# A change to a kernel

A Trainium2 kernel in raw Bass for eight cores. Each change is traced through the code before it is run; then its result is given, and at the end why.

## The inputs

From the reference program:

~~~python
kernel_name = 'mk_seq_preln_d1_jaxref_1024_325dd4'
def setup_inputs(seed: int = 0):
    np.random.seed(seed)
    _w = jnp.asarray
    def _L0_attn_setup():
        import jax, jax.numpy as jnp
        import numpy as np
        DIM = 1024
        HEADS = 16
        GROUPS = 4
        DIM_HEAD = 64
        INNER = HEADS * DIM_HEAD
        KV_DIM = 2 * DIM_HEAD * GROUPS
        B, N = (4, 2048)
        EPS = 1e-06
        def _layernorm(x, scale, bias, eps=EPS):
            mu = jnp.mean(x, axis=-1, keepdims=True)
            var = jnp.mean(jnp.square(x - mu), axis=-1, keepdims=True)
            return (x - mu) * jax.lax.rsqrt(var + eps) * scale + bias
        key = jax.random.key(seed)
        ks = jax.random.split(key, 10)
        lecun = lambda k, shape: jax.random.normal(k, shape, jnp.float32) * (1.0 / np.sqrt(shape[0]))
        return {'x': jax.random.normal(ks[0], (B, N, DIM), jnp.float32), 'ln_scale': jnp.ones((DIM,), jnp.float32), 'ln_bias': jnp.zeros((DIM,), jnp.float32), 'Wq': lecun(ks[1], (DIM, INNER)), 'Wkv': lecun(ks[2], (DIM, KV_DIM)), 'qn_scale': jnp.ones((DIM_HEAD,), jnp.float32), 'qn_bias': jnp.zeros((DIM_HEAD,), jnp.float32), 'kn_scale': jnp.ones((DIM_HEAD,), jnp.float32), 'kn_bias': jnp.zeros((DIM_HEAD,), jnp.float32), 'Wout': lecun(ks[3], (INNER, DIM))}
    _L0_attn_in = _L0_attn_setup()
    def _L0_ffn_setup():
        import jax, jax.numpy as jnp
        import numpy as np
        EMBED_DIM = 1024
        HIDDEN = 4 * EMBED_DIM
        BATCH, SEQ = (4, 4096)
        EPS = 1e-05
        def _quant_weight(w):
            s = jnp.clip(jnp.mean(jnp.abs(w)), EPS, None)
            wq = jnp.clip(jnp.round(w / s), -1.0, 1.0) * s
            return w + jax.lax.stop_gradient(wq - w)
        def _quant_act(x):
            scale = 127.0 / jnp.clip(jnp.max(jnp.abs(x), axis=-1, keepdims=True), EPS, None)
            xq = jnp.clip(jnp.round(x * scale), -128.0, 127.0) / scale
            return x + jax.lax.stop_gradient(xq - x)
        def _bitlinear(x, w):
            return jnp.einsum('bsi,oi->bso', _quant_act(x), _quant_weight(w))
        key = jax.random.key(seed)
        k1, k2, k3 = jax.random.split(key, 3)
        x = jax.random.normal(k1, (BATCH, SEQ, EMBED_DIM), dtype=jnp.float32)
        w1 = jax.random.normal(k2, (HIDDEN, EMBED_DIM), dtype=jnp.float32) * (1.0 / np.sqrt(EMBED_DIM))
        w2 = jax.random.normal(k3, (EMBED_DIM, HIDDEN), dtype=jnp.float32) * (1.0 / np.sqrt(HIDDEN))
        return {'x': x, 'w1': w1, 'w2': w2}
    _L0_ffn_in = _L0_ffn_setup()
    _d = {
        "L0_attn_x": _L0_attn_in["x"],
        "L0_attn_ln_scale": _L0_attn_in["ln_scale"],
        "L0_attn_ln_bias": _L0_attn_in["ln_bias"],
        "L0_attn_Wq": _L0_attn_in["Wq"],
        "L0_attn_Wkv": _L0_attn_in["Wkv"],
        "L0_attn_qn_scale": _L0_attn_in["qn_scale"],
        "L0_attn_qn_bias": _L0_attn_in["qn_bias"],
        "L0_attn_kn_scale": _L0_attn_in["kn_scale"],
        "L0_attn_kn_bias": _L0_attn_in["kn_bias"],
        "L0_attn_Wout": _L0_attn_in["Wout"],
        "L0_ffn_w1": _L0_ffn_in["w1"],
        "L0_ffn_w2": _L0_ffn_in["w2"],
    }
    _x0 = _d["L0_attn_x"]
    _d["L0_attn_x"] = jax.random.normal(jax.random.fold_in(jax.random.key(seed), 1), (16, 2048, 1024), dtype=_x0.dtype)
    del _x0
    return _d
~~~

## The kernel

This version passes the check below. Parts that the changes do not touch are left out, as marked.

~~~python
import numpy as np
import ml_dtypes
from contextlib import ExitStack
import concourse.bass as bass
import concourse.mybir as mybir
from concourse.bass_utils import run_bass_kernel_spmd
from concourse.alu_op_type import AluOpType as OP
F32 = mybir.dt.float32
BF16 = mybir.dt.bfloat16
F16 = mybir.dt.float16
F8 = mybir.dt.float8e4
AF = mybir.ActivationFunctionType
AX = mybir.AxisListType
NSEQ, N, D, NH, NG, DH, HID = 2, 2048, 1024, 16, 4, 64, 4096
NT = NSEQ * N // 128
NB = NSEQ * N // 512
RND = 1536.0
TABLES = "natural_log_exp_and_others"
SLOTS = {"SG": 6, "SH": 4, "LK": 8, "LX": 4, "LAO": 2, "OUT": 4}
DMA = ("CONST", "SG", "SH", "LK", "LX", "LAO", "AOS", "OUT", "SPL", "LXT", "WRO", "WRQ", "WQS", "WOS")
TILES = {1: (0, 2), 2: (2, 6), 3: (6, 10), 4: (10, 14), 5: (14, 18), 6: (18, 22), 7: (22, 26), 8: (26, 32)}
STAGE = {2: 3, 3: 7, 4: 11, 5: 15, 6: 19}
FIRST = 36
PE_JOBS = ("XT", "KV", "KT", "Q", "QT", "AT", "WO", "YT", "F1", "HT", "F2", "WS")
class Plan:
    def __init__(self):
        self.order = {e: [] for e in ("pe", "act", "dve", "pool", "sp")}
        self.count = {}
        self.value = {}
        self.bank = {}
        self.due = []
        self.now = 0
    def put(self, engine, kind, *ix):
        name = kind + (str(ix[-1] % SLOTS[kind]) if kind in SLOTS else "")
        self.count[name] = self.count.get(name, 0) + 1
        self.value[(kind, *ix)] = (name, self.count[name] * (16 if kind in DMA else 1))
        self.order[engine].append((kind, *ix))
        if kind in PE_JOBS:
            self.bank[(kind, *ix)] = len(self.bank)
    def at(self, delay, engine, kind, *ix):
        self.due.append((self.now + delay, engine, kind, *ix))
    def flush(self, until=None):
        left = []
        for k, (when, *job) in enumerate(self.due):
            if until is not None and tuple(until) in self.value:
                left = left + self.due[k:]
                break
            if when <= self.now or until is not None:
                self.put(*job)
            else:
                left.append((when, *job))
        self.due = left
    def need(self, *job):
        if job not in self.value:
            self.flush(until=job)
        assert job in self.value, job
def make_plan():
    pl = Plan()
    put, at = pl.put, pl.at
    def x_in(b):
        for T in range(4 * b, 4 * b + 4):
            put("sp", "LK", T)
            put("dve", "BN", T)
        put("act", "RX", b)
        if b < 4:
            put("dve", "NM", b)
    def x_norm(b):
        for T in range(4 * b, 4 * b + 4):
            put("act" if b < 4 else "dve", "XN", T)
    def xt(b, j):
        put("pe", "XT", b, j)
        put("act" if b < 4 else "dve", "XTE", b, j)
    def kv(T):
        put("pe", "KV", T)
        put("act", "KVE", T)
        put("pool", "KSQ", T)
        if T % 4:
            put("dve", "KRD", T - 1)
    def k_hat(b):
        if b > 0:
            put("sp", "SPL", b)
        put("dve", "KRD", 4 * b + 3)
        put("act", "RK", b)
        for T in range(4 * b, 4 * b + 4):
            put("pool", "KN", T)
    def kt(b):
        put("pe", "KT", b)
        put("dve", "KTE", b)
    def q(T, h):
        if T >= 2:
            pl.need("QN", T - 2)
        put("pe", "Q", T, h)
        put("dve", "QE", T, h)
        if h == 1:
            put("pool", "QSQ", T)
            at(2, "dve", "QRD", T)
            at(3, "act", "RQ", T)
            at(4, "dve", "QN", T)
    def qt(T):
        pl.need("QN", T)
        put("pe", "QT", T)
        put("dve", "QTE", T)
    def lao(T):
        put("sp", "LAO", T)
    def at_(T):
        put("pe", "AT", T)
        put("dve", "ATE", T)
    def wo(T, h):
        pl.need("LX", T)
        if T and h == 0:
            pl.need("YQ", T - 1)
        put("pe", "WO", T, h)
        put("dve", "WOE", T, h)
        if h == 1:
            put("dve", "BN3", T)
            at(2, "act", "R3", T)
            at(3, "dve", "YQ", T)
    def yt(T):
        pl.need("YQ", T)
        put("pe", "YT", T)
        put("dve", "YTE", T)
    def f1(T, n):
        if T and n == 0:
            pl.need("HQ", T - 1)
        put("pe", "F1", T, n)
        put("dve", "F1E", T, n)
        if n == 7:
            at(1, "act", "GEL", T)
            at(2, "dve", "HQ", T)
    def ht(T, j):
        pl.need("HQ", T)
        put("pe", "HT", T, j)
        put("dve", "HTE", T, j)
    def f2(T, h, k):
        if k == 0:
            put("pe", "F2", T, h)
        else:
            pl.order["pe"].append(("F2+", T, h, k))
        if k == 3:
            put("dve", "F2E", T, h)
            if h == 1:
                put("sp", "OUT", T)
                if T + 4 < NT:
                    at(1, "sp", "LX", T + 4)
    def F1(T):
        return [(2.0, f1, T, n) for n in range(8)]
    def F2(T):
        return [(2.0, f2, T, h, k) for h in (0, 1) for k in range(4)]
    def HT(T):
        return [(0.6, ht, T, j) for j in range(4)]
    def Q(T):
        return [(2.0, q, T, h) for h in (0, 1)]
    def WO(T):
        return [(2.0, wo, T, h) for h in (0, 1)]
    def sg_user(i):
        if i < 2:
            return ("dve", "WKC", i)
        if i < 6:
            return ("pool", "WQC", i - 2)
        if i < 10:
            return ("act", "WOC", i - 6)
        if i < 42:
            return ("act" if i % 2 else "dve", "WA" if i % 2 else "WD", (i - 10) // 16, (i - 10) % 16)
        return ("dve", "WT", 0, i - 42)
    def weights(i):
        if i < 58:
            job = sg_user(i)
            if job[1] == "WQC":
                put("dve", "WQM", job[2])
            put(*job)
            if job[1] == "WQC" and job[2] == 3:
                put("sp", "WQS", 0)
            if job[1] == "WOC" and job[2] == 3:
                put("sp", "WOS", 0)
            if i in (25, 41):
                put("pe", "WS", job[2])
                put("dve", "WSE", job[2])
        else:
            put("dve", "WT", 1, i - 58)
        if 2 <= i < 54:
            put("sp", "SG", i + 4)
        if 55 <= i < 71:
            put("sp", "SH", i - 55)
    put("pool", "ONES", 0)
    x_in(0)
    put("sp", "CONST", 0)
    put("sp", "SG", 0)
    put("sp", "SG", 1)
    x_norm(0)
    put("dve", "BND", 0)
    put("act", "BNA", 0)
    put("dve", "BNE", 0)
    weights(0)
    weights(1)
    x_in(1)
    for i in range(2, 6):
        put("sp", "SG", i)
    for b in range(5):
        for j in range(4):
            if b < 4:
                xt(b, j)
            if j == 1 and b:
                k_hat(b - 1)
        if b < 3:
            x_norm(b + 1)
            x_in(b + 2)
        if b:
            kt(b - 1)
        if b < 4:
            for T in range(4 * b, 4 * b + 4):
                kv(T)
            weights(2 + b)
    for T in range(4):
        for h in (0, 1):
            q(T, h)
        if T > 1:
            qt(T - 2)
        for i in range(3):
            weights(6 + 3 * T + i)
    qt(2)
    qt(3)
    stream = 18
    for p in range(NB + 1):
        jobs = []
        if p == 0:
            for b in range(4, 8):
                jobs += [(0.0, x_norm, b)]
                if b < 7:
                    jobs += [(0.0, x_in, b + 1)]
                jobs += [(0.6, xt, b, 0), (0.6, xt, b, 1)]
                if b > 4:
                    jobs += [(0.0, k_hat, b - 1)]
                jobs += [(0.6, xt, b, 2), (0.6, xt, b, 3)]
                if b > 4:
                    jobs += [(0.6, kt, b - 1)]
                jobs += [(2.0, kv, T) for T in range(4 * b, 4 * b + 4)]
            jobs += [(0.0, k_hat, 7)]
        A = 4 * (p + 1)
# ... lines 239 to 273 left out
        if hold:
            early = sum(j[0] for j in jobs[:hold[0]])
            base, then = early / (FIRST - 4), (total - early - bonus) / (64 - FIRST)
        for k in range(64):
            pl.now += 1
            gelu = any(d[2] == "GEL" and d[0] <= pl.now for d in pl.due)
            pl.flush()
            if hold and k == FIRST:
                jobs.pop(hold[0])
                base, granted = then, spent
            while stream < min(74, 18 + (56 * (64 * p + k)) // (64 + FIRST)):
                weights(stream)
                stream += 1
            granted += base + (bonus if gelu and 0 < p < NB else 0.0)
            mid = spent if 1 < p < NB and k == 0 else (spent + granted) / 2
            last = k == 63
            if p < NB:
# ... lines 291 to 317 left out
    def __init__(self, q, plan, sems):
        self.q, self.plan, self.sems, self.passed = q, plan, sems, {}
    def wait_ge(self, *job):
        name, value = self.plan.value[job]
        if self.passed.get(name, 0) < value:
            self.q.wait_ge(self.sems[name], value)
            self.passed[name] = value
def build_program(detect_races=True):
# ... lines 326 to 329 left out
    x_in = nc.dram_tensor("x", [NSEQ * N, D], F32, kind="ExternalInput").ap()
    wq_in = nc.dram_tensor("wq", [D, D], F32, kind="ExternalInput").ap()
    wkv_in = nc.dram_tensor("wkv", [D, 512], F32, kind="ExternalInput").ap()
    wout_in = nc.dram_tensor("wout", [D, D], F32, kind="ExternalInput").ap()
    w1t_in = nc.dram_tensor("w1t", [D, HID], F32, kind="ExternalInput").ap()
    w2t_in = nc.dram_tensor("w2t", [HID, D], F32, kind="ExternalInput").ap()
    ln2_in = nc.dram_tensor("ln2", [128, 16], F32, kind="ExternalInput").ap()
    qkn_in = nc.dram_tensor("qkn", [128, 4], F32, kind="ExternalInput").ap()
    qkr_in = nc.dram_tensor("qkr", [128, 256], F32, kind="ExternalInput").ap()
    idb_in = nc.dram_tensor("idb", [128, 128], BF16, kind="ExternalInput").ap()
    idh_in = nc.dram_tensor("idh", [128, 128], F16, kind="ExternalInput").ap()
    ones_in = nc.dram_tensor("ones", [128, 128], F32, kind="ExternalInput").ap()
    y_out = nc.dram_tensor("y", [NSEQ * N, D], F32, kind="ExternalOutput").ap()
    scr_x = nc.dram_tensor("scr_x", [NB, 128, 4096], BF16).ap()
    scr_ao = nc.dram_tensor("scr_ao", [NB, 128, 4096], BF16).ap()
    scr_wq = nc.dram_tensor("scr_wq", [128, 8192], BF16).ap()
    scr_wo = nc.dram_tensor("scr_wo", [128, 8192], BF16).ap()
    def sb(name, width, dt):
        return es.enter_context(nc.sbuf_tensor(name, [128, width], dt))[:]
    W1f = sb("W1", 8 * HID, F8)
    W1 = W1f.rearrange("p (c w) -> p c w", w=HID)
    WOB = W1f.bitcast(BF16)[:, 8192:16384]
    W2f = sb("W2", 32 * D, F8)
    W2 = W2f.rearrange("p (c w) -> p c w", w=D)
    WR = sb("WR", 8192, BF16)
    WRc = WR.rearrange("p (c w) -> p c w", w=D)
    K = sb("K", 2 * 2 * N, BF16).rearrange("p (s g n) -> p s g n", s=2, g=2)
    V = sb("V", 2 * 4 * 16 * 65, BF16).rearrange("p (s g k d) -> p s g k d", s=2, g=4, k=16)
    QB = [sb(f"QB{i}", 4096, BF16) for i in range(2)]
    QBc = [a.rearrange("p (c w) -> p c w", w=512) for a in QB]
    WKV = QBc[1]
    Pf = sb("P", 4 * 1024, BF16)
    P = Pf.rearrange("p (k w) -> p k w", w=1024)
    AOf = sb("AO", 4 * 1024, BF16)
    AO = AOf.rearrange("p (t w) -> p t w", w=1024)
    XS = sb("XS", 2 * 1024, F32).rearrange("p (k w) -> p k w", w=1024)
    XSb = XS.rearrange("p k w -> p (k w)").bitcast(BF16)
    AOL = XSb[:, 0:2048].rearrange("p (k w) -> p k w", w=1024)
    AOT = XSb[:, 2048:4096].rearrange("p (k c w) -> p k c w", k=2, c=8)
    XQ = sb("XQ", 1024, F32)
    X2 = sb("X2", 4 * 1024, F32).rearrange("p (k w) -> p k w", w=1024)
    XC = sb("XC", 1024, F32)
    YB = sb("YB", 1024, F32)
    YQ = YB.bitcast(F16)[:, 0:1024]
    YT = YB.bitcast(BF16)[:, 1024:2048].rearrange("p (c w) -> p c w", w=128)
    KR = YB.rearrange("p (k w) -> p k w", w=256)
    KS = XC.rearrange("p (k w) -> p k w", w=256)
    H = sb("H", HID, F32)
    HQ = sb("HQ", HID, F16)
    XN = HQ.bitcast(BF16).rearrange("p (t w) -> p t w", w=1024)
    HT = sb("HT", HID, BF16)
    HTc = HT.rearrange("p (c w) -> p c w", w=128)
    XT = [a.rearrange("p (c w) -> p c w", w=512) for a in (QB[0], HT, Pf, HT, XSb, HT, XSb, HT)]
    SG = [W2f.bitcast(F32)[:, 2048 * k:2048 * k + 2048] for k in range(4)] + \
        [H[:, 2048 * k:2048 * k + 2048] for k in range(2)]
    SH = [SG[4], SG[5], HQ.bitcast(F32), HT.bitcast(F32)]
    XK = [X2[:, k] for k in range(4)] + [W1f.bitcast(F32)[:, 1024 * k:1024 * k + 1024] for k in range(4)]
    QH = sb("QH", 2 * 1024, BF16).rearrange("p (k w) -> p k w", w=1024)
    KH = QH[:, 0].rearrange("p (t w) -> p t w", w=256)
    idb = sb("c_idb", 128, BF16)
    idh = sb("c_idh", 128, F16)
    ones = sb("c_ones", 128, F32)
    ln2 = sb("c_ln2", 16, F32)
    qkn = sb("c_qkn", 4, F32)
    qkr = AOf.bitcast(F32)[:, 0:256]
    cols = {}
    def col(name, width):
        cols[name] = sb("s_" + name, width, F32)
        return cols[name]
    cst = col("cst", 3)
    gtmp = AOf.bitcast(F32)[:, 256:512]
# ... lines 401 to 407 left out
    wsum = col("wsum", 32)
# ... lines 409 to 422 left out
    PS = es.enter_context(nc.psum_tensor("PS", [128, 2 * 1024], F32))[:].rearrange("p (k w) -> p k w", w=1024)
    PV = es.enter_context(nc.psum_tensor("PV", [128, 1024], F32))[:]
    PA = es.enter_context(nc.psum_tensor("PA", [128, 1024], F32))[:]
    PVr = PV.rearrange("p (r w) -> p r w", w=512)
    def bank(dt, *job):
        k = pl.bank[job] % 2
        return PA[:, 512 * k:512 * k + 512] if dt == F32 else \
            PA.bitcast(dt)[:, 1024 * k:1024 * k + 1024]
    CONSUMER = {"XT": "XTE", "KV": "KVE", "KT": "KTE", "Q": "QE", "QT": "QTE", "AT": "ATE", "WO": "WOE",
                "YT": "YTE", "F1": "F1E", "HT": "HTE", "F2": "F2E", "WS": "WSE"}
    by_bank = {n: job for job, n in pl.bank.items()}
    sems = {name: es.enter_context(nc.semaphore("m_" + name)) for name in pl.count}
    vseq = es.enter_context(nc.semaphore("vseq"))
    aseq = es.enter_context(nc.semaphore("aseq"))
    blk = es.enter_context(nc.Block())
    def stages(T):
        return max([2] + [p + 1 for p in STAGE if STAGE[p] + 2 <= T])
    @blk.sync
    def _(q):
        sp = Queue(q, pl, sems)
        for kind, *ix in pl.order["sp"]:
# ... lines 444 to 447 left out
            elif kind == "SG":
                i, = ix
                slot = SG[i % 6]
                if 6 <= i < 8:
                    sp.wait_ge("WKC", i - 6)
                elif 8 <= i < 12:
                    sp.wait_ge("WQC", i - 8)
                elif 12 <= i < 16:
                    sp.wait_ge("WOC", i - 12)
                elif 16 <= i < 48:
                    sp.wait_ge("WA" if i % 2 else "WD", (i - 16) // 16, (i - 16) % 16)
                elif i >= 48:
                    sp.wait_ge("WT", 0, i - 48)
                if i < 2:
                    q.dma_start(out=slot.rearrange("p (c w) -> p c w", w=512),
                                in_=wkv_in[512 * i:512 * i + 512].rearrange("(c p) w -> p c w", p=128)
                                ).then_inc(sems[f"SG{i % 6}"], 16)
                elif i < 10 or 26 <= i < 42:
                    w_in, r = (wq_in, i - 2) if i < 6 else (wout_in, i - 6) if i < 10 else (w2t_in, i - 26)
                    q.dma_start(out=slot.rearrange("p (c w) -> p c w", w=1024),
                                in_=w_in[256 * r:256 * r + 256].rearrange("(c p) w -> p c w", p=128)
                                ).then_inc(sems[f"SG{i % 6}"], 16)
                else:
                    r = (i - 10) % 16
                    q.dma_start(out=slot, in_=w1t_in[128 * (r // 2):128 * (r // 2) + 128,
                                                     2048 * (r % 2):2048 * (r % 2) + 2048]
                                ).then_inc(sems[f"SG{i % 6}"], 16)
            elif kind == "SH":
                r, = ix
                if r >= 4:
# ... lines 478 to 480 left out
                elif r == 2:
                    sp.wait_ge("XT", 7, 3)
                else:
                    sp.wait_ge("SPL", 7)
                    sp.wait_ge("KV", 31)
                q.dma_start(out=SH[r % 4].rearrange("p (c w) -> p c w", w=1024),
                            in_=w2t_in[256 * r:256 * r + 256].rearrange("(c p) w -> p c w", p=128)
                            ).then_inc(sems[f"SH{r % 4}"], 16)
            elif kind == "LK":
                T, = ix
                if T >= 8:
                    sp.wait_ge("XN", T - 8)
                q.dma_start(out=XK[T % 8], in_=x_in[128 * T:128 * T + 128]).then_inc(sems[f"LK{T % 8}"], 16)
            elif kind == "LX":
                T, = ix
                if T >= 4:
                    sp.wait_ge("OUT", T - 4)
                else:
                    sp.wait_ge("XN", 31)
                q.dma_start(out=X2[:, T % 4], in_=x_in[128 * T:128 * T + 128]).then_inc(sems[f"LX{T % 4}"], 16)
            elif kind == "AOS":
                p, = ix
                sp.wait_ge("NRM", 8 * p + 7)
                q.dma_start(out=scr_ao[p], in_=AOf).then_inc(sems["AOS"], 16)
            elif kind == "LAO":
                T, = ix
# ... lines 507 to 509 left out
                    sp.wait_ge("AT", T - 2)
                q.dma_start(out=AOL[:, T % 2], in_=scr_ao[T // 4, :, 1024 * (T % 4):1024 * (T % 4) + 1024]
                            ).then_inc(sems[f"LAO{T % 2}"], 16)
            elif kind == "SPL":
                b, = ix
                sp.wait_ge("XTE", b, 3)
                q.dma_start(out=scr_x[b], in_=(None, HT, Pf, HT, XSb, HT, XSb, HT)[b]).then_inc(sems["SPL"], 16)
            elif kind == "LXT":
                b, = ix
                sp.wait_ge("SPL", b)
                if b == 1:
                    sp.wait_ge("KV", 31)
                else:
                    sp.wait_ge("S", 128 * (b - 1) - 1)
                q.dma_start(out=QB[b % 2], in_=scr_x[b]).then_inc(sems["LXT"], 16)
            elif kind == "WQS":
                sp.wait_ge("WQC", 3)
# ... lines 527 to 540 left out
            elif kind == "OUT":
                T, = ix
                sp.wait_ge("F2E", T, 1)
                q.dma_start(out=y_out[128 * T:128 * T + 128], in_=X2[:, T % 4]).then_inc(sems[f"OUT{T % 4}"], 16)
        for T in range(NT - 4, NT):
            sp.wait_ge("OUT", T)
    @blk.tensor
    def _(q):
        pe = Queue(q, pl, sems)
        def free(kind, *ix):
            n = pl.bank[(kind, *ix)]
            if n >= 2:
                was, *wix = by_bank[n - 2]
                pe.wait_ge(CONSUMER[was], *wix)
        q.wait_ge(sems["CONST"], 96)
        for kind, *ix in pl.order["pe"]:
            if kind == "S":
# ... lines 558 to 563 left out
                pe.wait_ge("QTE", 4 * p + 3)
                pe.wait_ge("KTE", 4 * s + kt // 4)
                for r in (0, 1):
                    ins = q.matmul(out=PS[:, i % 2, 512 * r:512 * r + 512],
# ... lines 568 to 570 left out
            elif kind == "PV":
# ... lines 572 to 575 left out
                pe.wait_ge("EXP", i)
                pe.wait_ge("KVE", 16 * s + kt)
                pe.wait_ge("ONES", 0)
                if kt == 0 and u:
# ... lines 580 to 587 left out
            elif kind == "XT":
                b, j = ix
                free("XT", b, j)
                pe.wait_ge("XN", 4 * b + 3)
                o = bank(BF16, "XT", b, j)
                for c in (0, 1):
# ... lines 594 to 597 left out
            elif kind == "KV":
                T, = ix
# ... lines 600 to 609 left out
            elif kind == "KT":
# ... lines 611 to 614 left out
                for pr in (0, 1):
                    for t in range(4):
                        ins = q.transpose(out=o[:, 512 * pr + 128 * t:512 * pr + 128 * t + 128],
                                          in_=KH[:, t, 128 * pr:128 * pr + 128], identity=idb)
                ins.then_inc(sems["KT"], 1)
            elif kind == "Q":
                T, h = ix
# ... lines 622 to 636 left out
            elif kind == "QT":
                T, = ix
# ... lines 639 to 641 left out
                for c in range(8):
                    ins = q.transpose(out=o[:, 128 * c:128 * c + 128], in_=QH[:, T % 2, 128 * c:128 * c + 128],
                                      identity=idb)
                ins.then_inc(sems["QT"], 1)
            elif kind == "AT":
                T, = ix
                free("AT", T)
                pe.wait_ge("LAO", T)
                o = bank(BF16, "AT", T)
                for c in range(8):
# ... lines 652 to 664 left out
            elif kind == "YT":
                T, = ix
# ... lines 667 to 683 left out
            elif kind == "HT":
# ... lines 685 to 688 left out
                for c in range(8):
                    ins = q.transpose(out=o[:, 128 * c:128 * c + 128],
                                      in_=HQ[:, 1024 * j + 128 * c:1024 * j + 128 * c + 128], identity=idh)
                ins.then_inc(sems["HT"], 1)
            elif kind in ("F2", "F2+"):
                T, h, k = (*ix, 0) if kind == "F2" else ix
# ... lines 695 to 701 left out
                                   start=(c == 0), stop=(c == 31))
                if k == 3:
                    ins.then_inc(sems["F2"], 1)
            elif kind == "WS":
                m, = ix
                free("WS", m)
                pe.wait_ge("WA", m, 15)
                pe.wait_ge("WD", m, 14)
                o = bank(F32, "WS", m)
                q.matmul(out=o[:, 0:16], lhsT=ones, rhs=wsum[:, 16 * m:16 * m + 16],
                         start=True, stop=True).then_inc(sems["WS"], 1)
    @blk.scalar
    def _(q):
        act = Queue(q, pl, sems)
        seq = [0]
        def then(ins):
            ins.then_inc(aseq, 1)
            seq[0] += 1
            q.wait_ge(aseq, seq[0])
        q.preload_act_table_set(TABLES)
        act.wait_ge("ONES", 0)
        for kind, *ix in pl.order["act"]:
            if kind == "EXP":
# ... lines 725 to 728 left out
                act.wait_ge("BNE", 0)
                act.wait_ge("SPL", 2)
                act.wait_ge("KV", 11)
                q.activation(out=P[:, i % 4], in_=PS[:, i % 2], func=AF.Exp, bias=nbnd[:, 0:1],
                             scale=0.125).then_inc(sems["EXP"], 1)
            elif kind == "GEL":
                T, = ix
# ... lines 736 to 751 left out
            elif kind == "XN":
                T, = ix
# ... lines 754 to 757 left out
                q.activation(out=XN[:, t], in_=XK[T % 8], func=AF.Identity, bias=nmx[:, T:T + 1],
                             scale=rx[:, T:T + 1]).then_inc(sems["XN"], 1)
            elif kind == "XTE":
                b, j = ix
                act.wait_ge("XT", b, j)
                if j == 0 and b == 3:
                    act.wait_ge("SPL", 1)
                    act.wait_ge("KV", 7)
                o = bank(BF16, "XT", b, j)
# ... lines 767 to 772 left out
            elif kind == "KVE":
                T, = ix
# ... lines 775 to 790 left out
            elif kind == "RQ":
                T, = ix
# ... lines 793 to 797 left out
            elif kind == "R3":
                T, = ix
# ... lines 800 to 803 left out
            elif kind == "WOC":
                i, = ix
                act.wait_ge("SG", 6 + i)
                q.activation(out=WOB[:, 2048 * i:2048 * i + 2048], in_=SG[i],
                             func=AF.Copy).then_inc(sems["WOC"], 1)
            elif kind == "WA":
                m, r = ix
                act.wait_ge("SG", 10 + 16 * m + r)
                act.wait_ge("ONES", 0)
                w = SG[(10 + 16 * m + r) % 6]
                q.activation(out=w, in_=w, func=AF.Abs,
                             accum_out=wsum[:, 16 * m + r:16 * m + r + 1]).then_inc(sems["WA"], 1)
    @blk.gpsimd
    def _(q):
        pool = Queue(q, pl, sems)
        for kind, *ix in pl.order["pool"]:
            if kind == "ONES":
                q.memset(wsum, 0.0)
                for k, v in enumerate((1e-11, 1e-6, 1e-5)):
                    q.memset(cst[:, k:k + 1], v)
                q.memset(V.rearrange("p s g k d -> p (s g k) d")[:, :, 64:65], 1.0).then_inc(sems["ONES"], 1)
            elif kind == "WQC":
                i, = ix
                pool.wait_ge("WQM", i)
                q.tensor_tensor(out=WR[:, 2048 * i:2048 * i + 2048].rearrange("p (g d) -> p g d", d=64),
                                in0=SG[2 + i].rearrange("p (g d) -> p g d", d=64),
                                in1=gmean[:, 32 * i:32 * i + 32].unsqueeze(2).broadcast_to([128, 32, 64]),
                                op=OP.subtract).then_inc(sems["WQC"], 1)
            elif kind == "KSQ":
                T, = ix
                pool.wait_ge("KVE", T)
                if T >= 2:
                    pool.wait_ge("KRD", T - 2)
                q.tensor_tensor(out=KS[:, T % 2], in0=KR[:, T % 4], in1=KR[:, T % 4],
                                op=OP.mult).then_inc(sems["KSQ"], 1)
            elif kind == "KN":
                T, = ix
                b, t = divmod(T, 4)
                pool.wait_ge("RK", b)
                pool.wait_ge("KVE", T)
                if t == 0 and b:
                    pool.wait_ge("KT", b - 1)
                if t == 0 and b == 4:
                    pool.wait_ge("QT", 3)
                k = b % 2 * 16 + 4 * t
                q.tensor_tensor(out=KH[:, t].rearrange("p (g d) -> p g d", d=64),
                                in0=KR[:, T % 4].rearrange("p (g d) -> p g d", d=64),
                                in1=rk[:, k:k + 4].unsqueeze(2).broadcast_to([128, 4, 64]),
                                op=OP.mult).then_inc(sems["KN"], 1)
            elif kind == "QSQ":
                T, = ix
                pool.wait_ge("QE", T, 1)
                if T >= 1:
                    pool.wait_ge("QRD", T - 1)
                q.tensor_tensor(out=XQ, in0=XS[:, T % 2], in1=XS[:, T % 2],
                                op=OP.mult).then_inc(sems["QSQ"], 1)
    @blk.vector
    def _(q):
        dve = Queue(q, pl, sems)
        seq = [0]
        def then(ins):
            ins.then_inc(vseq, 1)
            seq[0] += 1
            q.wait_ge(vseq, seq[0])
        for kind, *ix in pl.order["dve"]:
# ... lines 869 to 884 left out
            elif kind == "BND":
# ... lines 886 to 895 left out
                q.tensor_reduce(out=gsum[:, 3:4], in_=g[:, 3], axis=AX.X, op=OP.add, apply_absolute_value=True)
                q.tensor_reduce(out=gsum[:, 1:3], in_=g[:, 1:3], axis=AX.X, op=OP.add).then_inc(sems["BND"], 1)
            elif kind == "BNE":
                dve.wait_ge("BNA", 0)
# ... lines 900 to 906 left out
            elif kind == "BN":
                T, = ix
                dve.wait_ge("LK", T)
                if T >= 2:
                    dve.wait_ge("BN", T - 2)
# ... lines 912 to 921 left out
            elif kind == "XN":
                T, = ix
# ... lines 924 to 928 left out
                q.tensor_scalar(out=XN[:, t], in0=XK[T % 8], scalar1=mvx[:, 2 * T:2 * T + 1],
                                scalar2=rx[:, T:T + 1], op0=OP.subtract, op1=OP.mult).then_inc(sems["XN"], 1)
            elif kind == "XTE":
                b, j = ix
# ... lines 933 to 935 left out
                elif j == 0:
                    dve.wait_ge("SPL", b - 2)
                    dve.wait_ge("KV", 4 * b - 5)
                o = bank(BF16, "XT", b, j)
# ... lines 940 to 945 left out
            elif kind == "KRD":
                T, = ix
                dve.wait_ge("KSQ", T)
                k = T // 4 % 2 * 16 + T % 4 * 4
                q.tensor_reduce(out=ssk[:, k:k + 4], in_=KS[:, T % 2].rearrange("p (g d) -> p g d", d=64),
                                axis=AX.X, op=OP.add).then_inc(sems["KRD"], 1)
            elif kind == "KTE":
                b, = ix
                dve.wait_ge("KT", b)
                s, k = divmod(b, 4)
                q.tensor_scalar(out=K[:, s, :, 512 * k:512 * k + 512],
# ... lines 957 to 959 left out
            elif kind == "QE":
# ... lines 961 to 964 left out
                if T >= 4:
                    dve.wait_ge("SPL", 6)
                    dve.wait_ge("KV", 27)
                if T >= 12:
# ... lines 969 to 971 left out
            elif kind == "QRD":
                T, = ix
                dve.wait_ge("QSQ", T)
                q.tensor_reduce(out=ssq[:, 16 * (T % 2):16 * (T % 2) + 16],
                                in_=XQ.rearrange("p (g d) -> p g d", d=64),
                                axis=AX.X, op=OP.add).then_inc(sems["QRD"], 1)
            elif kind == "QN":
                T, = ix
                dve.wait_ge("RQ", T)
                if T >= 2:
                    dve.wait_ge("QT", T - 2)
                if T < 8:
                    dve.wait_ge("KT", 4 * (T // 4) + 3)
                q.tensor_tensor(out=QH[:, T % 2].rearrange("p (g d) -> p g d", d=64),
                                in0=XS[:, T % 2].rearrange("p (g d) -> p g d", d=64),
                                in1=rq[:, 16 * (T % 2):16 * (T % 2) + 16].unsqueeze(2).broadcast_to([128, 16, 64]),
                                op=OP.mult).then_inc(sems["QN"], 1)
            elif kind == "QTE":
                T, = ix
                p, t = divmod(T, 4)
                dve.wait_ge("QT", T)
                if p == 0 and t == 0:
                    dve.wait_ge("KV", 3)
                q.tensor_scalar(out=QBc[p % 2][:, :, 128 * t:128 * t + 128],
# ... lines 996 to 998 left out
            elif kind == "ATE":
                T, = ix
# ... lines 1001 to 1006 left out
            elif kind == "WOE":
                T, h = ix
                dve.wait_ge("WO", T, h)
                dve.wait_ge("LX", T)
                q.tensor_tensor(out=X2[:, T % 4, 512 * h:512 * h + 512], in0=bank(F32, "WO", T, h),
                                in1=X2[:, T % 4, 512 * h:512 * h + 512], op=OP.add).then_inc(sems["WOE"], 1)
            elif kind == "BN3":
                T, = ix
# ... lines 1015 to 1024 left out
            elif kind == "YQ":
                T, = ix
# ... lines 1027 to 1041 left out
            elif kind == "YTE":
                T, = ix
# ... lines 1044 to 1046 left out
                q.tensor_scalar(out=YT, in0=bank(F16, "YT", T).rearrange("p (c w) -> p c w", w=128), scalar1=-RND,
                                scalar2=None, op0=OP.add).then_inc(sems["YTE"], 1)
            elif kind == "F1E":
                T, n = ix
# ... lines 1051 to 1055 left out
                q.tensor_scalar(out=H[:, 512 * n:512 * n + 512], in0=bank(F32, "F1", T, n), scalar1=c1[:, T:T + 1],
                                scalar2=None, op0=OP.mult).then_inc(sems["F1E"], 1)
            elif kind == "HQ":
                T, = ix
                dve.wait_ge("GEL", T)
                dve.wait_ge("WSE", 1)
                if T >= 1:
                    dve.wait_ge("HQ", T - 1)
                    dve.wait_ge("HT", T - 1, 3)
                else:
                    dve.wait_ge("XT", 7, 3)
# ... lines 1067 to 1074 left out
            elif kind == "HTE":
                T, j = ix
                dve.wait_ge("HT", T, j)
                if T >= 1:
                    dve.wait_ge("F2", T - 1, 1)
                else:
                    dve.wait_ge("SPL", 7)
                q.tensor_scalar(out=HT[:, 1024 * j:1024 * j + 1024], in0=bank(F16, "HT", T, j), scalar1=-RND,
                                scalar2=None, op0=OP.add).then_inc(sems["HTE"], 1)
            elif kind == "F2E":
                T, h = ix
# ... lines 1086 to 1090 left out
            elif kind == "WKC":
                i, = ix
                dve.wait_ge("SG", i)
                if i:
                    dve.wait_ge("WKC", i - 1)
# ... lines 1096 to 1108 left out
            elif kind == "WQM":
                i, = ix
                dve.wait_ge("SG", 2 + i)
                m = gmean[:, 32 * i:32 * i + 32]
                then(q.tensor_reduce(out=m, in_=SG[2 + i].rearrange("p (g d) -> p g d", d=64), axis=AX.X, op=OP.add))
                q.tensor_scalar(out=m, in0=m, scalar1=1.0 / 64, scalar2=None, op0=OP.mult).then_inc(sems["WQM"], 1)
            elif kind == "WSE":
                m, = ix
                dve.wait_ge("WS", m)
                r = wred[:, 16 * m:16 * m + 16]
                then(q.tensor_reduce(out=r[:, 0:1], in_=bank(F32, "WS", m)[:, 0:16], axis=AX.X, op=OP.add))
                then(q.tensor_scalar(out=r[:, 1:2], in0=r[:, 0:1], scalar1=1.0 / (D * HID), scalar2=1e-5,
                                     op0=OP.mult, op1=OP.max))
                q.tensor_scalar(out=r[:, 2:3], in0=r[:, 1:2], scalar1=1.0 / 127, scalar2=None, op0=OP.mult)
                q.tensor_scalar(out=r[:, 3:4], in0=r[:, 1:2], scalar1=0.5, scalar2=None, op0=OP.mult)
                q.tensor_scalar(out=r[:, 4:5], in0=r[:, 1:2], scalar1=-0.5, scalar2=None,
                                op0=OP.mult).then_inc(sems["WSE"], 1)
            elif kind == "WD":
                m, r = ix
                dve.wait_ge("SG", 10 + 16 * m + r)
                dve.wait_ge("ONES", 0)
                q.tensor_reduce(out=wsum[:, 16 * m + r:16 * m + r + 1], in_=SG[(10 + 16 * m + r) % 6], axis=AX.X,
                                op=OP.add, apply_absolute_value=True).then_inc(sems["WD"], 1)
            elif kind == "WT":
                m, r = ix
                dve.wait_ge("WSE", m)
                if m == 0:
                    dve.wait_ge("SG", 42 + r)
                    dve.wait_ge("WOS", 0)
                    dve.wait_ge("XN", 31)
                    src = SG[r % 6]
                else:
                    dve.wait_ge("SH", r)
                    dve.wait_ge("WT", 0, 15)
                    src = SH[r % 4]
                dst = W1[:, r // 2, 2048 * (r % 2):2048 * (r % 2) + 2048] if m == 0 else \
                    W2f[:, 2048 * r:2048 * r + 2048]
                then(q.tensor_scalar(out=dst, in0=src, scalar1=wred[:, 16 * m + 4:16 * m + 5], scalar2=None,
                                     op0=OP.is_lt, saturate=False))
                q.scalar_tensor_tensor(out=dst, in0=src, scalar=wred[:, 16 * m + 3:16 * m + 4], in1=dst,
# ... lines 1149 to 1151 left out
def head_order():
    out = []
    for c in range(8):
        a = c if c < 4 else c + 4
        out += list(range(64 * a, 64 * a + 64)) + list(range(64 * a + 256, 64 * a + 320))
    return np.array(out)
def make_inmaps(L):
# ... lines 1159 to 1162 left out
    shared = dict(
# ... lines 1164 to 1171 left out
        qkn=np.ascontiguousarray(np.stack([np.tile(a, 2) for a in norms], axis=1)),
        qkr=np.ascontiguousarray(np.tile(np.concatenate(norms)[None], (128, 1))),
# ... lines 1174 to 1183 left out
def kernel(**inputs):
    nc = build_program()
    maps = make_inmaps(inputs)
    res = run_bass_kernel_spmd(nc, maps, core_ids=list(range(8)))
    out = np.empty((16, N, D), dtype=np.float32)
    for core in range(8):
        out[2 * core:2 * core + 2] = res.results[core]["y"].reshape(NSEQ, N, D)
    return out
~~~

## The check

Each version is built for the chip and then run in the instruction-level simulator with its race detector on. The run must end, and the outputs must be finite and agree with the reference within bounds. A version can fail by a data race, a semaphore race, a deadlock, NaN or inf, wrong values, a read of memory that it has not written, or a refusal by the build. The simulator fills memory that was never written with NaN and refuses most reads of bytes that still belong to an earlier tile.

## Change 1, to the kernel above

~~~diff
--- before.py
+++ after.py
@@ -21,7 +21,12 @@
 TILES = {1: (0, 2), 2: (2, 6), 3: (6, 10), 4: (10, 14), 5: (14, 18), 6: (18, 22), 7: (22, 26), 8: (26, 32)}
 STAGE = {2: 3, 3: 7, 4: 11, 5: 15, 6: 19}
 FIRST = 36
+XNA = 4
 PE_JOBS = ("XT", "KV", "KT", "Q", "QT", "AT", "WO", "YT", "F1", "HT", "F2", "WS")
+def by_act(m, r):
+    return r % 2 == 1 and (m == 1 or r < 10)
+def chunk(j):
+    return 10 + j if j < 6 else j - 6
 class Plan:
     def __init__(self):
         self.order = {e: [] for e in ("pe", "act", "dve", "pool", "sp")}
@@ -61,12 +66,12 @@
         for T in range(4 * b, 4 * b + 4):
             put("sp", "LK", T)
             put("dve", "BN", T)
+    def x_norm(b):
         put("act", "RX", b)
         if b < 4:
             put("dve", "NM", b)
-    def x_norm(b):
         for T in range(4 * b, 4 * b + 4):
-            put("act" if b < 4 else "dve", "XN", T)
+            put("act" if T < XNA or b < 4 and T % 4 < 2 else "dve", "XN", T)
     def xt(b, j):
         put("pe", "XT", b, j)
         put("act" if b < 4 else "dve", "XTE", b, j)
@@ -160,7 +165,8 @@
         if i < 10:
             return ("act", "WOC", i - 6)
         if i < 42:
-            return ("act" if i % 2 else "dve", "WA" if i % 2 else "WD", (i - 10) // 16, (i - 10) % 16)
+            m, r = 1 - (i - 10) // 16, (i - 10) % 16
+            return ("act", "WA", m, r) if by_act(m, r) else ("dve", "WD", m, r)
         return ("dve", "WT", 0, i - 42)
     def weights(i):
         if i < 58:
@@ -177,16 +183,16 @@
                 put("dve", "WSE", job[2])
         else:
             put("dve", "WT", 1, i - 58)
-        if 2 <= i < 54:
-            put("sp", "SG", i + 4)
+        if 6 <= i < 37 or 43 <= i < 53:
+            put("sp", "SG", i + 5)
         if 55 <= i < 71:
             put("sp", "SH", i - 55)
     put("pool", "ONES", 0)
     x_in(0)
     put("sp", "CONST", 0)
+    x_norm(0)
     put("sp", "SG", 0)
     put("sp", "SG", 1)
-    x_norm(0)
     put("dve", "BND", 0)
     put("act", "BNA", 0)
     put("dve", "BNE", 0)
@@ -195,31 +201,70 @@
     x_in(1)
     for i in range(2, 6):
         put("sp", "SG", i)
-    for b in range(5):
-        for j in range(4):
-            if b < 4:
-                xt(b, j)
-            if j == 1 and b:
-                k_hat(b - 1)
-        if b < 3:
-            x_norm(b + 1)
-            x_in(b + 2)
-        if b:
-            kt(b - 1)
-        if b < 4:
-            for T in range(4 * b, 4 * b + 4):
-                kv(T)
-            weights(2 + b)
+    for j in range(4):
+        xt(0, j)
+    x_norm(1)
+    x_in(2)
     for T in range(4):
-        for h in (0, 1):
-            q(T, h)
-        if T > 1:
-            qt(T - 2)
-        for i in range(3):
-            weights(6 + 3 * T + i)
+        kv(T)
+    put("sp", "SG", 6)
+    put("sp", "SG", 7)
+    xt(1, 0)
+    xt(1, 1)
+    k_hat(0)
+    xt(1, 2)
+    xt(1, 3)
+    weights(2)
+    x_norm(2)
+    x_in(3)
+    kt(0)
+    kv(4)
+    kv(5)
+    weights(3)
+    kv(6)
+    kv(7)
+    xt(2, 0)
+    xt(2, 1)
+    k_hat(1)
+    weights(4)
+    xt(2, 2)
+    xt(2, 3)
+    weights(5)
+    x_norm(3)
+    kv(8)
+    kv(9)
+    kt(1)
+    kv(10)
+    kv(11)
+    put("sp", "SG", 8)
+    put("sp", "SG", 9)
+    put("sp", "SG", 10)
+    q(0, 0)
+    xt(3, 0)
+    q(0, 1)
+    xt(3, 1)
+    k_hat(2)
+    q(1, 0)
+    xt(3, 2)
+    q(1, 1)
+    xt(3, 3)
+    x_in(4)
+    kv(12)
+    qt(0)
+    kv(13)
+    kt(2)
+    kv(14)
+    qt(1)
+    kv(15)
+    q(2, 0)
+    q(2, 1)
+    k_hat(3)
+    q(3, 0)
     qt(2)
+    q(3, 1)
+    kt(3)
     qt(3)
-    stream = 18
+    stream = 6
     for p in range(NB + 1):
         jobs = []
         if p == 0:
@@ -281,7 +326,7 @@
             if hold and k == FIRST:
                 jobs.pop(hold[0])
                 base, granted = then, spent
-            while stream < min(74, 18 + (56 * (64 * p + k)) // (64 + FIRST)):
+            while stream < min(74, 6 + (68 * (64 * p + k)) // (64 + FIRST)):
                 weights(stream)
                 stream += 1
             granted += base + (bonus if gelu and 0 < p < NB else 0.0)
@@ -385,7 +430,7 @@
     SH = [SG[4], SG[5], HQ.bitcast(F32), HT.bitcast(F32)]
     XK = [X2[:, k] for k in range(4)] + [W1f.bitcast(F32)[:, 1024 * k:1024 * k + 1024] for k in range(4)]
     QH = sb("QH", 2 * 1024, BF16).rearrange("p (k w) -> p k w", w=1024)
-    KH = QH[:, 0].rearrange("p (t w) -> p t w", w=256)
+    KH = XC.bitcast(BF16)[:, 1024:2048].rearrange("p (t w) -> p t w", w=256)
     idb = sb("c_idb", 128, BF16)
     idh = sb("c_idh", 128, F16)
     ones = sb("c_ones", 128, F32)
@@ -454,21 +499,22 @@
                     sp.wait_ge("WQC", i - 8)
                 elif 12 <= i < 16:
                     sp.wait_ge("WOC", i - 12)
-                elif 16 <= i < 48:
-                    sp.wait_ge("WA" if i % 2 else "WD", (i - 16) // 16, (i - 16) % 16)
+                elif 16 <= i < 42:
+                    m, r = 1 - (i - 16) // 16, (i - 16) % 16
+                    sp.wait_ge("WA" if by_act(m, r) else "WD", m, r)
                 elif i >= 48:
                     sp.wait_ge("WT", 0, i - 48)
                 if i < 2:
                     q.dma_start(out=slot.rearrange("p (c w) -> p c w", w=512),
                                 in_=wkv_in[512 * i:512 * i + 512].rearrange("(c p) w -> p c w", p=128)
                                 ).then_inc(sems[f"SG{i % 6}"], 16)
-                elif i < 10 or 26 <= i < 42:
-                    w_in, r = (wq_in, i - 2) if i < 6 else (wout_in, i - 6) if i < 10 else (w2t_in, i - 26)
+                elif i < 26:
+                    w_in, r = (wq_in, i - 2) if i < 6 else (wout_in, i - 6) if i < 10 else (w2t_in, i - 10)
                     q.dma_start(out=slot.rearrange("p (c w) -> p c w", w=1024),
                                 in_=w_in[256 * r:256 * r + 256].rearrange("(c p) w -> p c w", p=128)
                                 ).then_inc(sems[f"SG{i % 6}"], 16)
                 else:
-                    r = (i - 10) % 16
+                    r = i - 26 if i < 42 else chunk(i - 42)
                     q.dma_start(out=slot, in_=w1t_in[128 * (r // 2):128 * (r // 2) + 128,
                                                      2048 * (r % 2):2048 * (r % 2) + 2048]
                                 ).then_inc(sems[f"SG{i % 6}"], 16)
@@ -489,7 +535,7 @@
             elif kind == "LK":
                 T, = ix
                 if T >= 8:
-                    sp.wait_ge("XN", T - 8)
+                    sp.wait_ge("XN", T // 4 * 4 - 5)
                 q.dma_start(out=XK[T % 8], in_=x_in[128 * T:128 * T + 128]).then_inc(sems[f"LK{T % 8}"], 16)
             elif kind == "LX":
                 T, = ix
@@ -705,8 +751,8 @@
             elif kind == "WS":
                 m, = ix
                 free("WS", m)
-                pe.wait_ge("WA", m, 15)
-                pe.wait_ge("WD", m, 14)
+                pe.wait_ge("WA", m, 15 if m else 9)
+                pe.wait_ge("WD", m, 14 if m else 15)
                 o = bank(F32, "WS", m)
                 q.matmul(out=o[:, 0:16], lhsT=ones, rhs=wsum[:, 16 * m:16 * m + 16],
                          start=True, stop=True).then_inc(sems["WS"], 1)
@@ -808,9 +854,9 @@
                              func=AF.Copy).then_inc(sems["WOC"], 1)
             elif kind == "WA":
                 m, r = ix
-                act.wait_ge("SG", 10 + 16 * m + r)
+                act.wait_ge("SG", 26 - 16 * m + r)
                 act.wait_ge("ONES", 0)
-                w = SG[(10 + 16 * m + r) % 6]
+                w = SG[(26 - 16 * m + r) % 6]
                 q.activation(out=w, in_=w, func=AF.Abs,
                              accum_out=wsum[:, 16 * m + r:16 * m + r + 1]).then_inc(sems["WA"], 1)
     @blk.gpsimd
@@ -843,8 +889,6 @@
                 pool.wait_ge("KVE", T)
                 if t == 0 and b:
                     pool.wait_ge("KT", b - 1)
-                if t == 0 and b == 4:
-                    pool.wait_ge("QT", 3)
                 k = b % 2 * 16 + 4 * t
                 q.tensor_tensor(out=KH[:, t].rearrange("p (g d) -> p g d", d=64),
                                 in0=KR[:, T % 4].rearrange("p (g d) -> p g d", d=64),
@@ -980,8 +1024,6 @@
                 dve.wait_ge("RQ", T)
                 if T >= 2:
                     dve.wait_ge("QT", T - 2)
-                if T < 8:
-                    dve.wait_ge("KT", 4 * (T // 4) + 3)
                 q.tensor_tensor(out=QH[:, T % 2].rearrange("p (g d) -> p g d", d=64),
                                 in0=XS[:, T % 2].rearrange("p (g d) -> p g d", d=64),
                                 in1=rq[:, 16 * (T % 2):16 * (T % 2) + 16].unsqueeze(2).broadcast_to([128, 16, 64]),
@@ -1125,18 +1167,20 @@
                                 op0=OP.mult).then_inc(sems["WSE"], 1)
             elif kind == "WD":
                 m, r = ix
-                dve.wait_ge("SG", 10 + 16 * m + r)
+                dve.wait_ge("SG", 26 - 16 * m + r)
                 dve.wait_ge("ONES", 0)
-                q.tensor_reduce(out=wsum[:, 16 * m + r:16 * m + r + 1], in_=SG[(10 + 16 * m + r) % 6], axis=AX.X,
+                q.tensor_reduce(out=wsum[:, 16 * m + r:16 * m + r + 1], in_=SG[(26 - 16 * m + r) % 6], axis=AX.X,
                                 op=OP.add, apply_absolute_value=True).then_inc(sems["WD"], 1)
             elif kind == "WT":
                 m, r = ix
                 dve.wait_ge("WSE", m)
                 if m == 0:
-                    dve.wait_ge("SG", 42 + r)
+                    if r >= 6:
+                        dve.wait_ge("SG", 42 + r)
                     dve.wait_ge("WOS", 0)
                     dve.wait_ge("XN", 31)
                     src = SG[r % 6]
+                    r = chunk(r)
                 else:
                     dve.wait_ge("SH", r)
                     dve.wait_ge("WT", 0, 15)
~~~

### Trace

1. Hunks in order.
- Constants: `XNA = 4`, `by_act(m, r)`, `chunk(j)`.
- `x_in`/`x_norm`: RX and NM move into `x_norm`. XN goes to act if `T < 4 or (b < 4 and T % 4 < 2)`, else to dve. Touches semaphore "XN" and buffers XN, XK.
- `sg_user`: w2 (m=1) is summed first. Engine is chosen by `by_act`. Semaphores WA, WD.
- `weights`: SG i+5 is issued for 6≤i<37 and 43≤i<53.
- Prologue: reordered by hand. SG 6 to 10 are placed explicitly. Q jobs are interleaved with block 3. `stream = 6`.
- Stream rate: 6 + 68·(…)//100.
- KH moves from `QH[:, 0]` to the upper half of XC.
- SP "SG": new waits and sources. SG 42 to 47 are no longer issued.
- SP "LK": waits on XN `T // 4 * 4 - 5`.
- PE "WS": new last WA/WD indices.
- WA, WD: slot index 26−16m+r.
- KN loses its wait on QT 3. QN loses its wait on KT.
- WT m=0: waits SG only for r≥6; destination uses `chunk(r)`.

2. How a wait value is formed. `put` does `self.count[name] += 1` with `name = kind`, since XN is not in SLOTS. The value of ("XN", T) is its place in plan order, T+1, whatever the engine. Both engine bodies end in `.then_inc(sems["XN"], 1)`. A value names a specific job only while the increments arrive in plan order.

3. XN in the passing code. Act does T=0..15 (values 1..16) and dve does T=16..31. `x_norm(4)` comes in p=0, behind dve work that depends on PE jobs which waited for XN 15. The hand-over between the two engines happens once.

4. XN after the change, by hand.
- b=0: act T=0,1,2,3, values 1..4.
- b=1: act T=4,5 (values 5,6), dve T=6,7 (values 7,8).
- b=2: act 8,9 and dve 10,11.
- b=3: act 12,13 and dve 14,15.
- b≥4: all dve.

For b=1 the act order is RX 1, XN 4, XN 5. The dve order is NM 1, XN 6, XN 7. Dve's XN reads `mvx` and `rx`; act's reads `nmx` and `rx`. The waits of both bodies (lines 754 to 757 and 924 to 928) are left out and the diff does not change them. The printed lines hold no wait ordering XN 6 on dve after XN 5 on act. Increments 5 to 8 come from two engines in either order.

5. Does any wait fall on an ambiguous value?
- PE XT: `pe.wait_ge("XN", 4 * b + 3)` gives 4, 8, 12, 16, each the end of a block. Value 8 means all of block 1 is done, provided no XN of block 2 increments early.
- XN of block 2 overwrites `XN[:, t]`, which XT of block 1 reads. The guard for that lies in the left-out lines. In the printed order XN 8 on act follows XTE(1,0..3), each with `act.wait_ge("XT", b, j)`, and XT(1,j) waited for value 8. So act's XN 8 is dispatched only after 8 is reached.
- Dve's XN 10 needs `rx` from RX 2, which sits on act after the same XTE jobs. Blocks do not mix.
- SP LK: T=8..11 gives 8−5=3, value 4. T=12..15 gives XN 7, value 8. T=16..19 gives XN 11, value 12. T=28..31 gives XN 23. All are block ends, and they cover the reader T−8 of slot `XK[T % 8]`.
- "XN", 31 is the total.

Every printed wait is on a complete block.

6. WA and WD. WA m=1 has r=1,3,…,15 (8 jobs) and m=0 has r=1,…,9. WD m=1 has even r up to 14; m=0 has even r plus 11, 13, 15. Each kind stays on one engine. WS 1 waits WA(1,15) and WD(1,14); WS 0 waits WA(0,9) and WD(0,15). All four exist and are the last of their kind. At i=25 `job[2]` is 1, at i=41 it is 0. All 32 `wsum` columns are written.

7. SG ring.
- SG i, 16≤i<42, waits on the user of chunk i−6, with m = 1−(i−16)//16. For i=16 that is WD(1,0), the user of SG 10, slot 4. For i=41 it is (0,9), the user of SG 35.
- `weights(i)` puts user i and then SG i+5, whose wait is on user i−1, already put. SG 11 (i=6) waits WQC 3. SG 6 and 7 wait on WKC; SG 8, 9, 10 wait on WQC 0, 1, 2, all put before them.
- SG 36..41 hold w1 chunks 10..15 in slots 0..5. WT(0,0..5) reads `SG[r % 6]` and writes `chunk(r)` = 10..15, which matches.
- WA writes Abs in place (`out=w, in_=w`), so those chunks must go through WD. For r=10..15, `by_act(0, r)` is false, so the signs survive.
- WT waits WSE 0, which follows WS 0, which follows WD(0,15).
- SG 48..57 load `chunk(6..15)` = 0..9 into slot i%6 = r%6, waiting WT(0, i−48). SG 48 is put at i=43, after WT(0,0) at i=42.
- WOB occupies W1f bytes 16384..32767. Chunks 10..15 write bytes 20480 and up, now first, but behind `dve.wait_ge("WOS", 0)`.

The ring closes.

8. KH in XC. KS uses `T % 2` slots, bytes 0..2047. KH takes BF16 elements 1024..2047, bytes 2048..4095, so the two are disjoint. KN writes KH before KT reads it, and `pool.wait_ge("KT", b - 1)` stays. KH no longer aliases QH, so the two removed waits have no remaining purpose there. Later users of XC are in left-out lines and already shared XC with KS.

9. Q moved forward.
- QB[0] is both XT[0] and the QTE target. Q(0..3) reads XT[0], and QTE(0) writes `QBc[0][:, :, 0:128]`, the columns of tile 0. QT 0 needs QN 0, which follows both Q(0,h), so tile 0 was read. Q(2) and Q(3) read other columns.
- XS is written by QE; XT[4] aliases XSb and is written in p=0, as before.
- Q(0,0) needs all four WQC. They are put at weights(2..5), before it. PE's wait is in left-out lines.
- `q(2, 0)` needs QN 0, which `qt(0)` already flushed. `qt(1)` flushes QN 1. `q(3,0)` has its need met; `qt(2)` flushes QN 2.

10. WKV aliases QB[1], and LXT 1 waits KV 31, unchanged. SG slots 0 and 1 get Wout at SG 6 and 7 after WKC, and are read by WOC in p=0. WOC writes WOB, bytes 16384 and up; XK[4..7] is bytes 0..16383, disjoint.

11. Deadlock check on the SP queue. `x_in(4)` LK 16 waits XN 11, put earlier. SG 8 waits WQC 0 on pool, put earlier. Every printed wait names a job put before it in one global plan order, as far as SP's own waits go, which argues against a cycle among them. The faster stream reaches 74 at 64p+k=100, as before. The new engine split means act XN 4 waits on NM 1, put before it.

12. Remaining risk. The left-out dve XN body was written for T≥16 only, and the act body for T<16. Step 5 leaves dve's XN 6 unordered against act's XN 4 and 5 on one semaphore. Any wait on an XN value inside block 1, 2 or 3 would be met by different increments; none is printed. Dve XN 6 overwriting `XN[:, 2]` follows RX 1, which follows XTE(0,3) on act and so XT(0,3).

13. Weighing. No printed line gives a certain fault. The riskiest new item is the XN semaphore with two incrementing engines; it is closed by `sp.wait_ge("XN", T // 4 * 4 - 5)` and `pe.wait_ge("XN", 4 * b + 3)`, both block totals. Next come the reuse of slots 0..5 without reload, closed by `by_act`, and the interleaved prologue, whose PE and QE waits are partly left out. The forecast is a pass, with a race in the reordered prologue as the main alternative.

Verdict before the run: it passes the check (chance of passing: 57 in 100).

### Result

The version failed with a semaphore race.

~~~text
SemaphoreRace: Activation (I-20354) waits for semaphore $136 m_SPL >= 16, which can be met by SP (I-81) (incremented it to 16) and also by SP (I-88) (incremented it to 32): on hardware the wait may pass after either.
~~~

## Trying a fix

Semaphore m_SPL counts the spills `scr_x[b]`: I-81 is SPL 1, I-88 is SPL 2. The Activation wait for 16 is `act.wait_ge("SPL", 1)` in XTE(3, 0), before HT is rewritten. SPL 2 waits only for XTE(2, 3), which precedes that wait, and nothing shown makes SP see SPL 1 complete. The DMAs spread over engines, so sharing SP's queue does not order their increments, and 16 can mix both. Change 1's prologue lines set it off. A repair must order SPL 2 after XTE(3, 0)'s wait or after SPL 1's completion. A wait at the SPL issue gives the second, keeps the new prologue, and mends later spills, whose waits have the same shape.

~~~diff
--- before.py
+++ after.py
@@ -560,4 +560,6 @@
                 b, = ix
                 sp.wait_ge("XTE", b, 3)
+                if b > 1:
+                    sp.wait_ge("SPL", b - 1)
                 q.dma_start(out=scr_x[b], in_=(None, HT, Pf, HT, XSb, HT, XSb, HT)[b]).then_inc(sems["SPL"], 16)
             elif kind == "LXT":
~~~

Each spill after the first is issued only once the previous one has added its full 16, so 32 and every later count follow the increments that an earlier wait counted. The new wait names a DMA already issued on SP, with no later job in front of it, so it adds no cycle. The count and the buffers stay. The main risk is a second fault in the reordered prologue or in the new place of KH, hidden until now; a pass is still more likely. Chance of passing: 69 in 100.

The patched version passed the check.

The run confirms that ordering the spills removes the reported race and uncovers no second fault; the patched version was not run on a chip. The patch cures the fault and gives up the overlap of one spill with the next. "A repair must order SPL 2" is too strong: separate semaphores would need neither order. Making SPL 2 wait for XTE(3, 0) is another place.

## Why change 1 failed

The Trainium skill, "DMA: Bandwidth & Descriptors", gives the rule: each engine posts its own +1, so two DMAs in flight on one semaphore can fill each other's count. Before the change, `x_in(4)` put LK 16 to 19 and RX 4 between SPL 1 and the wait in XTE(3, 0); the change puts LK 16 to 19 after `k_hat(2)` and RX 4 into `x_norm(4)`. That is likely why the earlier version passed, but RX's waits are unprinted and no run tested it. A chip can be harmed: HT overwritten while SPL 1 still reads it corrupts `scr_x[1]`.

The trace in hindsight. No step visited the SPL semaphore. Step 1 noted "Prologue: reordered by hand", but later steps checked only the XN, WA and WD values, the SG ring, aliases and the order of the Q jobs. Step 11 walked the SP queue for deadlock alone: "Every printed wait names a job put before it in one global plan order". That argues against a cycle; it does not show that a plan-order value identifies its job, which step 2 had itself said holds "only while the increments arrive in plan order".

The printed code showed that "SPL" is in `DMA` but not in `SLOTS`. Listing SP's jobs from `k_hat(1)` to `k_hat(2)` would have shown the missing order. Step 13's forecast of a pass was wrong.

Step 11's "act XN 4 waits on NM 1" rests on unprinted lines and should not have been stated as fact. Step 13 ranked the two-engine XN semaphore as riskiest; the patched version keeps it unchanged.

To carry over. When a change reorders a hand-written schedule, list every semaphore that several DMAs share. For each wait on it, check whether each increment that the wait does not count is ordered either after the wait or after the increments that it counts; either order is enough.
